# A change to a kernel

A Trainium2 kernel in raw Bass. Each change is traced through the code before it is run; then its result is given, and at the end why.

## The inputs

From the reference program:

~~~python
kernel_name = 'mk_xattn_ffn_d2_seqx_r8_28faa9'
~~~

The reference program's inputs, by name, type and shape:

~~~text
x: float32 [4, 512, 128]
ctx_1024: float32 [4, 77, 128]
mask_BxSxS2_ik0: int32 [4, 512, 77]
L0_xattn_fm_w: float32 [8, 8]
L0_xattn_fm_b: float32 [8]
L0_xattn_fc_w: float32 [128, 256]
L0_xattn_fc_b: float32 [128]
L0_ffn_gate_W: float32 [128, 8]
L0_ffn_W1: float32 [8, 128, 64]
L0_ffn_b1: float32 [8, 64]
L0_ffn_W2: float32 [8, 64, 128]
L0_ffn_b2: float32 [8, 128]
L0_ffn_Ws1: float32 [128, 64]
L0_ffn_bs1: float32 [64]
L0_ffn_Ws2: float32 [64, 128]
L0_ffn_bs2: float32 [128]
L0_ffn_route_scale: float32 []
L1_xattn_Wq: float32 [128, 128]
L1_xattn_bq: float32 [128]
L1_xattn_Wk: float32 [128, 128]
L1_xattn_bk: float32 [128]
L1_xattn_Wv: float32 [128, 128]
L1_xattn_bv: float32 [128]
L1_xattn_Wo: float32 [128, 128]
L1_xattn_bo: float32 [128]
L1_ffn_gate_w: float32 [8, 128]
L1_ffn_gate_up_w: float32 [8, 1024, 128]
L1_ffn_down_w: float32 [8, 128, 512]
~~~

## The kernel

This version passes the check below. Parts that the changes do not touch are left out, as marked.

~~~python
from contextlib import ExitStack
import concourse.bass as bass
from concourse import mybir
F32 = mybir.dt.float32
F32R = mybir.dt.float32r
BF16 = mybir.dt.bfloat16
I32 = mybir.dt.int32
ALU = mybir.AluOpType
ACT = mybir.ActivationFunctionType
AX = mybir.AxisListType
P = 128
NB, SEQ, D = 4, 512, 128
NI = SEQ // P
KEYS = 77
HEADS, HD, FD = 16, 8, 16
GH = 4
NG = HEADS // GH
GK = GH * KEYS
R = P // GH
E0, H0 = 8, 64
E1, F1 = 8, 512
WR = 3
NT = NB * NI
# ... lines 24 to 31 left out
STEPS = NB * NG
# ... lines 33 to 41 left out
    return [(b, n), (b, n + 1)]
TURN_MAX = {NG - 1: 1, 2 * NG - 1: 2, 3 * NG - 2: 3}
# ... lines 44 to 49 stand in the diff
UNROLL = 8
PACK = 6
LOOP0 = 4
LOOP1 = LOOP0 + (NBLK - 1 - LOOP0) // UNROLL * UNROLL
def two_layer_kernel(nc, A, out):
    with ExitStack() as ctx:
        def sem(name):
            return ctx.enter_context(nc.semaphore(name))
        def sb(name, shape, dt=F32, at=ctx):
            return at.enter_context(nc.sbuf_tensor(name, shape, dt))
# ... lines 60 to 66 stand in the diff
        mv = sb("mv", [P, NB, NI, 2])
        rstd = sb("rstd", [P, NB, NI])
# ... lines 69 to 86 stand in the diff
        wT = pack2[:, D:4 * D].rearrange("p (n d) -> p n d", n=3)
        fcT = pack2[:, 4 * D:6 * D].rearrange("p (a d) -> p a d", a=2)
# ... lines 89 to 91 left out
        maskb = mask_i[:, :, :].bitcast(F32)
        keyA = sb("keyA", [P, NB * KEYS])
# ... lines 94 to 107 stand in the diff
        qh = sb("qh", [P, 2, NG, SEQ], F32R, at=l0)
        kst = sb("kst", [P, NG, NB * KEYS + P - KEYS], at=l0)
# ... lines 110 to 114 left out
        pack0 = sb("pack0", [P, P + 2 + GH], at=l0)
# ... lines 116 to 126 left out
        selGt = sb("selGt", [3 * E0, 3, 4 * P], BF16, at=l0)
        rec = sb("rec", [P, 2, NI, GH], at=l0)
        on = sb("on", [P, 2, NI, HEADS * FD], at=l0)
        onT = sb("onT", [P, NI, 2, P], at=l0)
        l0.close()
# ... lines 132 to 139 stand in the diff
        slots = ExitStack()
        b_hot = sb("b_hot", [P, CH * NT, NBLK], BF16, at=slots)
# ... lines 142 to 164 left out
        before = sb("before", [P, E1, E1])
# ... lines 166 to 194 left out
        XT2 = (0, 1, 7, 1)
        XT3 = (5, 5, 5, 1)
        UPT = (2, 3, 0)
        def load_sem(name):
            return sem("ld_" + name)
        ld_x = [load_sem(f"x{b}") for b in range(NB)]
        ld_l0, ld_ctx, ld_w, ld_small, ld_mask = (load_sem(n) for n in ("l0", "ctx", "w", "small", "mask"))
        ld_up = [load_sem(f"up{e}") for e in range(E1)]
        ld_dn = [load_sem(f"dn{e}") for e in range(E1)]
# ... lines 204 to 210 stand in the diff
        pe_fold, dve_fold = sem("pe_fold"), sem("dve_fold")
        dve_mv, dve_xn, pe_xT, xT_ready = sem("dve_mv"), sem("dve_xn"), sem("pe_xT"), sem("act_xT")
        pe_z, act_qs = sem("pe_z"), sem("act_qs")
        pe_max, dve_max, pe_nmT, act_mT = (sem(n) for n in ("pe_max", "dve_max", "pe_nmT", "act_mT"))
        shifted = [[sem(f"shifted{h}{g}") for g in range(NG)] for h in range(2)]
        pe_sc, act_ex, pe_av, act_oT, pe_T, dve_on, pe_onT, act_onT, pe_fc = (
            sem(n) for n in ("pe_sc", "act_ex", "pe_av", "act_oT", "pe_T", "dve_on", "pe_onT", "act_onT", "pe_fc"))
        dve_x = sem("dve_x")
        pe_lg, act_lg, dve_g, pe_gT, dve_gT, pe_G, pe_h, act_h, dve_hg, pe_y = (
            sem(n) for n in ("pe_lg", "act_lg", "dve_g", "pe_gT", "dve_gT", "pe_G", "pe_h", "act_h", "dve_hg", "pe_y"))
        pe_s1, dve_s1, act_s1, pe_pT, act_pT, pe_o1 = (sem(n) for n in ("pe_s1", "dve_s1", "act_s1", "pe_pT", "act_pT", "pe_o1"))
# ... lines 222 to 231 left out
        act_y, dve_y, dve_out = sem("act_y"), sem("dve_y"), sem("dve_out")
# ... lines 233 to 239 left out
        def col(name):
            return A[name].rearrange("(n a) -> n a", a=1)
# ... lines 242 to 248 stand in the diff
            sp.dma_start(x[:, 0, 2:4, :], x_dram[0][:, 2:4, :]).then_inc(ld_x[0], 16)
            sp.dma_start(pack0[:, :], A["pack0"]).then_inc(ld_l0, 16)
            sp.dma_start(ctxT[:, :], A["ctx_1024"]).then_inc(ld_ctx, 16)
            for b in range(1, NB):
# ... lines 253 to 264 stand in the diff
            for g in range(NG):
                sp.wait_ge(act_mT, g + 1)
                sp.dma_start(qs[FD:P:R, 0, g, :], mT0[:, g, :]).then_inc(shifted[0][g], 16)
            for b in range(1, NB):
                sp.wait_ge(act_mT, NG + b)
                for g in range(NG):
                    sp.dma_start(qs[FD:P:R, b, g, :], mT[GH * g:GH * g + GH, b % 2, :]).then_inc(shifted[b % 2][g], 16)
            sp.wait_ge(pe_fc, NB)
            sp.wait_ge(dve_on, STEPS)
            sp.wait_ge(act_onT, NB * NI)
# ... lines 275 to 291 left out
        def wide(ap, *shape):
            return ap.to_broadcast(list(shape))
        @block.gpsimd
        def _(g):
            link = [0]
            def ordered(ins):
                link[0] += 1
                ins.then_inc(pool_const, 1)
                g.wait_ge(pool_const, link[0])
            def band(t, pattern, mult, width, base=0):
                ordered(g.affine_select(out=t, in_=t, compare_op=ALU.is_ge, fill=0.0, base=base,
                                        pattern=pattern, channel_multiplier=mult))
                ordered(g.affine_select(out=t, in_=t, compare_op=ALU.is_ge, fill=0.0, base=width - 1 - base,
                                        pattern=[[-s, n] for s, n in pattern], channel_multiplier=-mult))
            def layernorm_rstd(k, b):
# ... lines 307 to 321 stand in the diff
            ordered(g.memset(neghalf[:, :], -0.5))
            g.memset(Vx[:, :, :], 0.0)
            g.memset(kst[:, :, NB * KEYS:], 0.0).then_inc(pool_zero, 1)
            def spread_keys(b, g0, g1):
                n = g1 - g0
                g.tensor_tensor(kb[:, b, g0:g1, :].bitcast(F32R).rearrange("p g (j k) -> p g j k", j=GH),
                                wide(kst[:, g0:g1, b * KEYS:(b + 1) * KEYS].unsqueeze(2), P, n, GH, KEYS),
                                wide(maskJ[:, :].unsqueeze(1).unsqueeze(3), P, n, GH, KEYS), ALU.mult).then_inc(pool_kb, 1)
# ... lines 330 to 346 left out
            spread_keys(2, 0, NG)
# ... lines 348 to 354 stand in the diff
                round_queries(3, q)
            for part in range(3):
                ordered(g.memset(selGt[:, part, :], 1.0))
# ... lines 358 to 370 stand in the diff
            layernorm_rstd(1, 0)
            layernorm_rstd(1, 1)
            g.wait_ge(dve_fold, 4)
            g.tensor_tensor(maskb[:, :, :].rearrange("p b (i k) -> p b i k", i=NI),
                            maskb[:, :, :].rearrange("p b (i k) -> p b i k", i=NI),
                            wide(keyc[:, :].rearrange("p (b i k) -> p b i k", b=NB, i=1), P, NB, NI, KEYS), ALU.add)\
# ... lines 377 to 386 stand in the diff
                if value is not None:
                    ordered(g.memset(t, value))
# ... lines 389 to 430 left out
        def _(v):
            link = [0]
            def step(ins):
                link[0] += 1
                ins.then_inc(dve_link, 1)
            def settle():
                v.wait_ge(dve_link, link[0])
            def layernorm_stats(b):
                for i in range(NI):
                    step(v.bn_stats(stats[:, b, i, :], x[:, b, i, :]))
                settle()
                for i in range(NI):
                    ins = v.bn_aggr(mv[:, b, i, :], stats[:, b, i, :])
                    if i < NI - 1:
                        step(ins)
                settle()
                ins.then_inc(dve_mv, 1)
            def layernorm_apply(k, b):
                v.wait_ge(pool_rstd, k * NB + b + 1)
                for i in range(NI):
                    v.tensor_scalar(xn[:, b, i, :], x[:, b, i, :], mv[:, b, i, 0:1], rstd[:, b, i:i + 1],
                                    ALU.subtract, ALU.mult).then_inc(dve_xn, 1)
            def first_best(t0, t1, src, best, onehot_):
# ... lines 454 to 466 left out
            def second_best(t0, t1):
                t = slice(t0, t1)
                step(v.scalar_tensor_tensor(out=r_a[:, t, :], in0=r_o1[:, t, :], scalar=-BIG, in1=r_s[:, t, :],
                                            op0=ALU.mult, op1=ALU.add))
                settle()
                first_best(t0, t1, r_a, 2, r_o2)
            def best_weights(t0, t1):
                m, t = r_m, slice(t0, t1)
                step(v.tensor_tensor(m[:, 4, t], m[:, 0, t], m[:, 2, t], ALU.add))
                settle()
                step(v.reciprocal(m[:, 5, t], m[:, 4, t]))
                settle()
                step(v.tensor_tensor(m[:, 0, t], m[:, 0, t], m[:, 5, t], ALU.mult))
                step(v.tensor_tensor(m[:, 2, t], m[:, 2, t], m[:, 5, t], ALU.mult))
                settle()
# ... lines 482 to 488 left out
            def normalise(G):
                b, g = divmod(G, NG)
                v.wait_ge(pe_T, G + 1)
                if b >= 2 and g == 0:
                    v.wait_ge(pe_onT, NI * (b - 1))
                o = bank[7].rearrange("p (i j r) -> p i j r", i=NI, j=GH)
                step(v.reciprocal(rec[:, G % 2, :, :], o[:, :, :, FD]))
                settle()
                v.tensor_tensor(on[:, b % 2, :, GH * FD * g:GH * FD * (g + 1)].rearrange("p i (j f) -> p i j f", j=GH),
                                o[:, :, :, 0:FD], wide(rec[:, G % 2, :, :].unsqueeze(3), P, NI, GH, FD),
                                ALU.mult).then_inc(dve_on, 1)
            def fold(n):
                v.wait_ge(pe_fold, n + 1)
                if n < 2:
                    v.tensor_scalar((KT, VT)[n][:, :], bank[4][:, 0:NB * KEYS], bqkv[:, 1 + n:2 + n], None, ALU.add).then_inc(dve_fold, 1)
# ... lines 504 to 510 stand in the diff
                step(v.tensor_scalar(r_s[:, t, :], r_s[:, t, :], 1.0, None, ALU.add))
                settle()
                step(v.reciprocal(r_s[:, t, :], r_s[:, t, :]))
                settle()
                step(v.tensor_scalar(r_s[:, t, :], r_s[:, t, :], route_scale[:, 0:1], None, ALU.mult))
                settle()
            def gate_parts(t0, t1):
                t, n = slice(t0, t1), t1 - t0
                step(v.tensor_tensor(r_o1[:, t, :], r_o1[:, t, :], wide(r_m[:, 0, t].unsqueeze(2), P, n, E0), ALU.mult))
                step(v.tensor_tensor(r_o2[:, t, :], r_o2[:, t, :], wide(r_m[:, 2, t].unsqueeze(2), P, n, E0), ALU.mult))
# ... lines 521 to 538 stand in the diff
            v.wait_ge(ld_l0, 16)
            v.tensor_tensor(bz[:, :], fmb, sgn, ALU.mult).then_inc(dve_bz, 1)
            v.wait_ge(ld_x[0], 32)
            layernorm_stats(0)
            layernorm_apply(0, 0)
            for b in range(1, 3):
                v.wait_ge(ld_x[b], 16)
                layernorm_stats(b)
            for n in range(NI):
                max_of(0, n)
# ... lines 549 to 555 stand in the diff
                if G >= 2:
                    normalise(G - 2)
# ... lines 558 to 560 left out
                if G == 1:
                    v.wait_ge(ld_x[NB - 1], 16)
                    layernorm_stats(NB - 1)
                if g == 0 and b + 2 < NB:
# ... lines 565 to 620 stand in the diff
                if b >= 2:
# ... lines 622 to 628 left out
                v.scalar_tensor_tensor(out=s, in0=wide(scm[:, b % 2, :].unsqueeze(2), P, NI, KEYS), scalar=-BIG / 2,
                                       in1=s, op0=ALU.max, op1=ALU.subtract).then_inc(dve_s1, 1)
            def low_weights(e):
                for c in range(2):
# ... lines 633 to 635 left out
                    v.tensor_tensor(uplo[:, cols], bank[UPT[c]], uphi[:, cols].bitcast(F32), ALU.subtract).then_inc(dve_upT, 1)
            def attention1_out(b):
                v.wait_ge(pe_o1, b + 1)
# ... lines 639 to 648 stand in the diff
                settle()
                v.wait_ge(dve_x, 2 * NB + b + 1)
# ... lines 651 to 791 left out
        def _(s):
            def copy_xT(k, b, src):
                s.wait_ge(pe_xT, k * NB + b + 1)
                s.activation(xnT[:, b, :], src, ACT.Copy).then_inc(xT_ready, 1)
# ... lines 796 to 808 left out
            def copy_mT0(g):
                s.wait_ge(pe_nmT, g + 1)
                s.activation(mT0[:, g, :], bank[7][0:GH, :], ACT.Copy, scale=-1.0).then_inc(act_mT, 1)
            def copy_mT(b):
                s.wait_ge(pe_nmT, NG + b)
                s.activation(mT[:, b % 2, :], bank[4][0:HEADS, :], ACT.Copy, scale=-1.0).then_inc(act_mT, 1)
            def copy_oT(G):
                s.wait_ge(pe_av, G + 1)
                if G >= 2:
                    s.wait_ge(pe_T, G - 1)
                s.activation(oT[:, G % 2, :], bank[6], ACT.Copy).then_inc(act_oT, 1)
# ... lines 820 to 826 stand in the diff
            keys(NG - 1)
# ... lines 828 to 837 left out
            def gate_exp(part, t0, t1):
                s.wait_ge(pe_lg, part + 1)
# ... lines 840 to 846 stand in the diff
                    queries(b + 2, 0, 2)
# ... lines 848 to 850 left out
                if G < STEPS:
                    for h in range(2):
# ... lines 853 to 858 left out
                        s.activation(ex[0:KEYS, p % RING, :, :], ps[0:KEYS, 2 * h:2 * h + 2, :], ACT.Exp, scale=SCALE).then_inc(act_ex, 1)
# ... lines 860 to 867 left out
                if G in TURN_XN:
# ... lines 869 to 898 stand in the diff
                    s.wait_ge(pe_upT, 3 * e + c + 1)
                    cols = slice((2 * e + c) * SEQ, (2 * e + c + 1) * SEQ)
                    dst = uphi[:, cols] if c < 2 else dnT[:, e * F1:(e + 1) * F1]
                    s.activation(dst, bank[UPT[c]], ACT.Copy).then_inc(act_upT, 1)
# ... lines 903 to 961 left out
        def _(pe):
            def mm(out_, lhsT, rhs, start=True, stop=True):
                return pe.matmul(out_, lhsT, rhs, start=start, stop=stop, skip_group_check=True)
            def transpose_xn(k, b, dst):
                for i in range(NI):
                    pe.wait_ge(dve_xn, (k * NB + b) * NI + i + 1)
                    ins = pe.transpose(dst[:, i * P:(i + 1) * P], xn[:, b, i, :], ident[:, :])
                ins.then_inc(pe_xT, 1)
# ... lines 970 to 1027 left out
            def values(G):
                b, g = divmod(G, NG)
                pe.wait_ge(act_ex, 2 * G + 2)
                if g == 0:
                    pe.wait_ge(act_vx, b + 1)
                if G >= 1:
                    pe.wait_ge(act_oT, G)
                for j in range(GH):
                    ins = mm(bank[6][R * j:R * j + R, :], Vx[:, b, g * P + R * j:g * P + R * j + R],
                             ex[:, (2 * G + j // 2) % RING, j % 2, :])
                ins.then_inc(pe_av, 1)
            def turn_values(G):
                b, g = divmod(G + 2, NG)
                pe.wait_ge(act_oT, G + 1)
                if G >= 1:
                    pe.wait_ge(dve_on, G)
                if G + 1 in TURN_KEYS:
                    pe.wait_ge(act_vx, TURN_KEYS[G + 1] + 1)
                if G + 1 in TURN_XN:
                    pe.wait_ge(xT_ready, TURN_XN[G + 1] + 1)
                if b >= 1 and g == 3:
# ... lines 1049 to 1055 stand in the diff
                ins.then_inc(pe_T, 1)
            def turn_on(b, pair, dst):
                for i in range(2):
                    for a in range(2):
                        at = (2 * i + a) * P
                        ins = pe.transpose(dst[:, at:at + P], on[:, b % 2, 2 * pair + i, a * P:(a + 1) * P], ident[:, :])
# ... lines 1062 to 1071 stand in the diff
                pe.wait_ge(xT_ready, NB + b + 1)
                for i in range(NI):
                    at = (b * NI + i) * E0
                    ins = mm(dst[:, at:at + E0], xnT[:, b, i * P:(i + 1) * P], gate0)
                if last:
                    ins.then_inc(pe_lg, 1)
            def fold(n):
# ... lines 1079 to 1117 left out
                max_job(0, n)
# ... lines 1119 to 1125 stand in the diff
                    queries(b + 2)
                elif G < STEPS:
# ... lines 1128 to 1130 left out
                if G == 0:
                    for n in range(14, HEADS):
# ... lines 1133 to 1141 stand in the diff
                if G in TURN_MAX:
                    turn_max(TURN_MAX[G])
# ... lines 1144 to 1147 left out
                if G in TURN_KEYS:
                    pe.wait_ge(dve_on, G - 1)
                    turn_keys(TURN_KEYS[G], bank[7])
                if G in TURN_XN:
                    if G == 1:
                        pe.wait_ge(act_mT, NG)
                    else:
                        pe.wait_ge(dve_on, G - 1)
                    transpose_xn(0, TURN_XN[G], bank[7])
                if 1 <= b < NB and g >= 2:
                    pe.wait_ge(dve_on, G - 1)
                    turn_on(b - 1, g - 2, bank[7])
                if b >= 2 and g == 0:
                    pe.wait_ge(dve_on, G - 1)
# ... lines 1162 to 1253 stand in the diff
                    pe.wait_ge(dve_s1, b - 1)
                for i in range(NI):
# ... lines 1256 to 1258 left out
            def turn_weights(e):
                pe.wait_ge(ld_up[e], 16)
                pe.wait_ge(ld_dn[e], 16)
                if e == 0:
                    pe.wait_ge(xT_ready, 2 * NB + 1)
# ... lines 1264 to 1301 left out
            def expert_logits(b):
                pe.wait_ge(xT_ready, 3 * NB + b + 1)
                for i in range(NI):
                    at = (b * NI + i) * E1
# ... lines 1306 to 1422 left out
            down(last - 2, last % 2, e[-3])
# ... lines 1424 to 1431 stand in the diff
    pack0 = _np.zeros((NG, GH, HD, P + 2 + GH), _np.float32)
# ... lines 1433 to 1435 left out
    pack0 = pack0.reshape(P, P + 2 + GH)
# ... lines 1437 to 1444 left out
    pack1 = _np.concatenate([
        a["L0_ffn_W1"].transpose(1, 0, 2).reshape(D, E0 * H0), a["L0_ffn_Ws1"], a["L0_ffn_gate_W"],
        a["L0_ffn_W2"].reshape(4, P, D).transpose(1, 0, 2).reshape(P, 4 * D), a["L0_ffn_b1"].reshape(4, P).T], axis=1)
    pack2 = _np.concatenate([
# ... lines 1449 to 1455 stand in the diff
    from concourse import mybir as _mybir
# ... lines 1457 to 1473 left out
~~~

## The check

Each version is built for the chip and then run in the instruction-level simulator with its race detector on. The run must end, and the outputs must be finite and agree with the reference within bounds. A version can fail by a data race, a semaphore race, a deadlock, NaN or inf, wrong values, a read of memory that it has not written, or a refusal by the build. The simulator fills memory that was never written with NaN and refuses most reads of bytes that still belong to an earlier tile.

## Change 1, to the kernel above

~~~diff
--- before.py
+++ after.py
@@ -44,6 +44,9 @@
 TURN_KEYS = {2: 1, NG: 2, 2 * NG + 1: 3}
 TURN_XN = {1: 2, NG + 1: 3}
 EARLY = 2
+GR = 32
+FC_ROW = 3 * E0 + 1
+BR = 3 * GR
 HOT_DVE = 27
 VAL_DVE = 8
 XR = 4
@@ -60,7 +63,6 @@
         ps = ctx.enter_context(nc.psum_tensor("ps", [P, 8, 512], F32))
         bank = [ps[:, i, :] for i in range(8)]
         x = sb("x", [P, NB, NI, D])
-        xb = sb("xb", [P, NB, NI, D])
         xn = sb("xn", [P, NB, NI, D])
         xnT = sb("xnT", [P, NB, SEQ])
         stats = sb("stats", [P, NB, NI, 6])
@@ -69,18 +71,20 @@
         ident = sb("ident", [P, P])
         identb = sb("identb", [P, P], BF16)
         neghalf = sb("neghalf", [P, NI])
-        biases = sb("biases", [P, 3, D])
+        bo = sb("bo", [P, D])
         pack1 = sb("pack1", [P, E0 * H0 + H0 + E0 + 4 * D + 4])
         W1 = pack1[:, 0:E0 * H0]
         Ws1 = pack1[:, E0 * H0:E0 * H0 + H0]
         gate0 = pack1[:, E0 * H0 + H0:E0 * H0 + H0 + E0]
         W2 = pack1[:, E0 * H0 + H0 + E0:E0 * H0 + H0 + E0 + 4 * D].rearrange("p (c d) -> p c d", c=4)
         b1 = pack1[:, E0 * H0 + H0 + E0 + 4 * D:E0 * H0 + H0 + E0 + 4 * D + 4]
-        Ws2 = sb("Ws2", [H0, D])
-        bs1 = sb("bs1", [H0, 1])
-        b2 = sb("b2", [3 * E0, D])
-        b2s = sb("b2s", [3 * E0, 3, D], BF16)
-        b2r = sb("b2r", [3 * E0, D])
+        Ws2 = sb("Ws2", [P, D])
+        bs1 = sb("bs1", [P, 1])
+        b2 = sb("b2", [BR, D])
+        b2p = sb("b2p", [BR, 3, D], BF16)
+        b2s = sb("b2s", [BR, D], BF16)
+        b2r = sb("b2r", [BR, D])
+        onecol = sb("onecol", [BR, 1], BF16)
         route_scale = sb("route_scale", [P, 1])
         pack2 = sb("pack2", [P, 6 * D + E1 + 3])
         wq = pack2[:, 0:D]
@@ -94,14 +98,14 @@
         keyc = sb("keyc", [P, NB * KEYS])
         Vo = sb("Vo", [KEYS, NB, D + 1])
         iota8 = sb("iota8", [P, NT, E0])
-        selG = sb("selG", [3 * E0, 4, P], BF16)
+        selG = sb("selG", [BR, 4, P], BF16)
         r_s = sb("r_s", [P, NT, E0])
         r_a = sb("r_a", [P, NT, E0])
         r_b = sb("r_b", [P, NT, E0])
         r_o1 = sb("r_o1", [P, NT, E0])
         r_o2 = sb("r_o2", [P, NT, E0])
         r_m = sb("r_m", [P, 6, NT])
-        g3 = sb("g3", [P, NT, 3, E0], BF16)
+        g3 = sb("g3", [P, NT, 3, GR], BF16)
         g3r = sb("g3r", [P, NT, E0])
         l0 = ExitStack()
         qs = sb("qs", [P, NB, NG, SEQ], at=l0)
@@ -132,8 +136,8 @@
         mlp = ExitStack()
         hraw = sb("hraw", [P, 2, SEQ], at=mlp)
         hg = sb("hg", [P, 2, 4, SEQ], at=mlp)
-        hs = sb("hs", [H0, 2, SEQ], at=mlp)
-        gT3 = sb("gT3", [3 * E0, NB, SEQ], BF16, at=mlp)
+        hs = sb("hs", [P, 2, SEQ // 2], at=mlp)
+        gT3 = sb("gT3", [BR, NB, SEQ], BF16, at=mlp)
         mlp.close()
         r_hot = sb("r_hot", [P, CH * NT, P], BF16)
         b_val = sb("b_val", [P, CH * NT, 2, NBLK], BF16)
@@ -204,7 +208,7 @@
         stored = sem("stored")
         pool_ident, pool_const, pool_moe, pool_mask, pool_pad, pool_kb = (
             sem("pool_" + n) for n in ("ident", "const", "moe", "mask", "pad", "kb"))
-        pool_xb, pool_rstd = sem("pool_xb"), sem("pool_rstd")
+        pool_rstd, pool_bias = sem("pool_rstd"), sem("pool_bias")
         dve_zero, pool_zero, pool_qh = sem("dve_zero"), sem("pool_zero"), sem("pool_qh")
         dve_link = sem("dve_link")
         dve_bz, pe_kz, act_kst, pe_vt, act_vx = (sem(n) for n in ("dve_bz", "pe_kz", "act_kst", "pe_vt", "act_vx"))
@@ -242,7 +246,7 @@
         def everywhere(name, n=P):
             return A[name].partition_broadcast(n)
         block = ctx.enter_context(nc.Block())
-        N_SMALL = 10
+        N_SMALL = 8
         @block.sync
         def _(sp):
             sp.dma_start(x[:, 0, 0:2, :], x_dram[0][:, 0:2, :]).then_inc(ld_x[0], 16)
@@ -253,12 +257,11 @@
                 sp.dma_start(x[:, b, :, :], x_dram[b]).then_inc(ld_x[b], 16)
             sp.dma_start(pack1[:, :], A["pack1"]).then_inc(ld_small, 16)
             sp.dma_start(pack2[:, :], A["pack2"]).then_inc(ld_w, 16)
-            for n, name in enumerate(("L0_xattn_fc_b", "L0_ffn_bs2", "L1_xattn_bo")):
-                sp.dma_start(biases[:, n, :], everywhere(name)).then_inc(ld_small, 16)
-            sp.dma_start(Ws2[:, :], A["L0_ffn_Ws2"]).then_inc(ld_small, 16)
-            sp.dma_start(bs1[:, :], col("L0_ffn_bs1")).then_inc(ld_small, 16)
-            for t in range(3):
-                sp.dma_start(b2[E0 * t:E0 * t + E0, :], A["L0_ffn_b2"]).then_inc(ld_small, 16)
+            sp.dma_start(bo[:, :], everywhere("L1_xattn_bo")).then_inc(ld_small, 16)
+            for u in range(2):
+                sp.dma_start(Ws2[u * H0:u * H0 + H0, :], A["L0_ffn_Ws2"]).then_inc(ld_small, 16)
+                sp.dma_start(bs1[u * H0:u * H0 + H0, :], col("L0_ffn_bs1")).then_inc(ld_small, 16)
+            sp.dma_start(b2[:, :], A["pack3"]).then_inc(ld_small, 16)
             sp.dma_start(route_scale[:, :], A["L0_ffn_route_scale"].partition_broadcast(P)).then_inc(ld_small, 16)
             for b in range(NB):
                 sp.dma_start(mask_i[:, b, :].rearrange("p (i k) -> p i k", i=NI), mask_dram[b]).then_inc(ld_mask, 16)
@@ -307,15 +310,6 @@
                 g.wait_ge(dve_mv, k * NB + b + 1)
                 ordered(g.tensor_scalar(rstd[:, b, :], mv[:, b, :, 1], EPS, None, ALU.add))
                 g.tensor_tensor(rstd[:, b, :], rstd[:, b, :], neghalf[:, :], ALU.pow).then_inc(pool_rstd, 1)
-            def add_bias(k):
-                for b in range(NB):
-                    if k == 0:
-                        g.wait_ge(ld_x[b], 16)
-                        g.wait_ge(ld_small, 16 * N_SMALL)
-                    else:
-                        g.wait_ge(dve_x, (k - 1) * NB + b + 1)
-                    g.tensor_tensor(xb[:, b, :, :], x[:, b, :, :], wide(biases[:, k:k + 1, :], P, NI, D), ALU.add)\
-                        .then_inc(pool_xb, 1)
             ordered(g.memset(ident[:, :], 1.0))
             band(ident[:, :], [[-1, P]], 1, 1)
             g.tensor_copy(identb[:, :], ident[:, :]).then_inc(pool_ident, 1)
@@ -348,7 +342,6 @@
             for q in range(NG):
                 round_queries(2, q)
             spread_keys(3, 0, NG)
-            add_bias(0)
             ordered(g.iota(iota8[:, :, :], pattern=[[0, NT], [-1, E0]], base=E0, channel_multiplier=0,
                            allow_small_or_imprecise_dtypes=True))
             for q in range(NG):
@@ -358,13 +351,22 @@
                 band(selGt[:, part, :], [[1, 4 * P]], -H0, H0, base=H0 * E0 * part)
             ordered(g.tensor_tensor(selGt[:, 0, :], selGt[:, 0, :], selGt[:, 1, :], ALU.add))
             ordered(g.tensor_tensor(selGt[:, 0, :], selGt[:, 0, :], selGt[:, 2, :], ALU.add))
-            ordered(g.tensor_copy(selG[:, :, :].rearrange("q c r -> q (c r)"), selGt[:, 0, :]))
+            ordered(g.memset(selG[:, :, :], 0.0))
+            ordered(g.tensor_copy(selG[0:3 * E0, :, :].rearrange("q c r -> q (c r)"), selGt[:, 0, :]))
+            ordered(g.memset(g3[:, :, :, :], 0.0))
+            ordered(g.memset(g3[:, :, :, 3 * E0:3 * E0 + 1], 1.0))
             g.wait_ge(ld_small, 16 * N_SMALL)
-            ordered(g.tensor_copy(b2s[:, 0, :], b2[:, :]))
-            ordered(g.tensor_tensor(b2r[:, :], b2[:, :], b2s[:, 0, :], ALU.subtract))
-            ordered(g.tensor_copy(b2s[:, 1, :], b2r[:, :]))
-            ordered(g.tensor_tensor(b2r[:, :], b2r[:, :], b2s[:, 1, :], ALU.subtract))
-            ordered(g.tensor_copy(b2s[:, 2, :], b2r[:, :]))
+            ordered(g.tensor_copy(b2p[:, 0, :], b2[:, :]))
+            ordered(g.tensor_tensor(b2r[:, :], b2[:, :], b2p[:, 0, :], ALU.subtract))
+            ordered(g.tensor_copy(b2p[:, 1, :], b2r[:, :]))
+            ordered(g.tensor_tensor(b2r[:, :], b2r[:, :], b2p[:, 1, :], ALU.subtract))
+            ordered(g.tensor_copy(b2p[:, 2, :], b2r[:, :]))
+            for t in range(3):
+                ordered(g.tensor_copy(b2s[GR * t:GR * t + GR, :], b2p[GR * t:GR * t + GR, t, :]))
+            ordered(g.tensor_tensor(onecol[:, :], identb[0:BR, FC_ROW:FC_ROW + 1],
+                                    identb[0:BR, GR + FC_ROW:GR + FC_ROW + 1], ALU.add))
+            g.tensor_tensor(onecol[:, :], onecol[:, :], identb[0:BR, 2 * GR + FC_ROW:2 * GR + FC_ROW + 1], ALU.add)\
+                .then_inc(pool_bias, 1)
             g.wait_ge(ld_mask, 16 * NB)
             ordered(g.tensor_scalar(maskb[:, :, :], mask_i[:, :, :], 0.0, -BIG, ALU.is_equal, ALU.mult))
             g.memset(Vo[:, :, D:D + 1], 1.0).then_inc(pool_moe, 1)
@@ -377,10 +379,8 @@
                 .then_inc(pool_mask, 1)
             for b in range(2, NB):
                 layernorm_rstd(1, b)
-            add_bias(1)
             for b in range(NB):
                 layernorm_rstd(2, b)
-            add_bias(2)
             for b in range(NB):
                 layernorm_rstd(3, b)
             def const(t, value=None, **iota):
@@ -504,7 +504,9 @@
                 elif n < 4:
                     v.tensor_copy((keyA, keyc)[n - 2][:, :], bank[4][:, 0:NB * KEYS]).then_inc(dve_fold, 1)
                 else:
-                    v.tensor_copy(Vo[:, :, 0:D], bank[4][0:KEYS, :].rearrange("k (b d) -> k b d", b=NB)).then_inc(dve_fold, 1)
+                    v.wait_ge(ld_small, 16 * N_SMALL)
+                    v.tensor_tensor(Vo[:, :, 0:D], bank[4][0:KEYS, :].rearrange("k (b d) -> k b d", b=NB),
+                                    wide(bo[0:KEYS, :].unsqueeze(1), KEYS, NB, D), ALU.add).then_inc(dve_fold, 1)
             def gate_scores(part, t0, t1):
                 t = slice(t0, t1)
                 v.wait_ge(act_lg, part + 1)
@@ -521,18 +523,20 @@
                 settle()
                 step(v.tensor_tensor(g3r[:, t, :], r_o1[:, t, :], r_o2[:, t, :], ALU.add))
                 settle()
-                step(v.tensor_copy(g3[:, t, 0, :], g3r[:, t, :]))
-                settle()
-                step(v.tensor_tensor(g3r[:, t, :], g3r[:, t, :], g3[:, t, 0, :], ALU.subtract))
-                settle()
-                step(v.tensor_copy(g3[:, t, 1, :], g3r[:, t, :]))
-                settle()
-                v.tensor_tensor(g3[:, t, 2, :], g3r[:, t, :], g3[:, t, 1, :], ALU.subtract).then_inc(dve_g, 1)
+                v.wait_ge(pool_moe, 1)
+                step(v.tensor_copy(g3[:, t, 0, 0:E0], g3r[:, t, :]))
+                settle()
+                step(v.tensor_tensor(g3r[:, t, :], g3r[:, t, :], g3[:, t, 0, 0:E0], ALU.subtract))
+                settle()
+                step(v.tensor_copy(g3[:, t, 0, E0:2 * E0], g3r[:, t, :]))
+                settle()
+                step(v.tensor_tensor(g3[:, t, 0, 2 * E0:3 * E0], g3r[:, t, :], g3[:, t, 0, E0:2 * E0], ALU.subtract))
+                settle()
+                v.tensor_copy(g3[:, t, 1:3, 0:3 * E0], wide(g3[:, t, 0:1, 0:3 * E0], P, n, 2, 3 * E0)).then_inc(dve_g, 1)
             def attention_out(b):
                 v.wait_ge(pe_fc, b + 1)
-                v.wait_ge(pool_xb, b + 1)
-                v.tensor_tensor(x[:, b, :, :].rearrange("p i d -> p (i d)"), bank[7 if b < NB - 1 else 0],
-                                xb[:, b, :, :].rearrange("p i d -> p (i d)"), ALU.add).then_inc(dve_x, 1)
+                v.tensor_tensor(x[:, b, :, :].rearrange("p i d -> p (i d)"), bank[0 if b == NB - 2 else 7],
+                                x[:, b, :, :].rearrange("p i d -> p (i d)"), ALU.add).then_inc(dve_x, 1)
                 v.wait_ge(dve_x, b + 1)
                 layernorm_stats(b)
             v.memset(ex[P // 2:P, 0:RING // 2, :, :], 0.0).then_inc(dve_zero, 1)
@@ -549,7 +553,7 @@
             layernorm_apply(0, 1)
             for n in range(NI, HEADS):
                 max_of(0, n)
-            for G in range(STEPS + 2):
+            for G in range(STEPS):
                 b, g = divmod(G, NG)
                 for job in maxima(G, 0):
                     max_of(*job)
@@ -565,56 +569,73 @@
                     layernorm_apply(0, b + 2)
                 if b == NB - 1:
                     fold(g)
-                if G == STEPS:
-                    fold(NG)
-                if b >= 2 and g == 0:
+                if b >= 2 and g == 0 and G < STEPS:
                     attention_out(b - 2)
-                if b >= 2 and g == 1:
+                if b >= 2 and g == 1 and G < STEPS:
                     layernorm_apply(1, b - 2)
-                if G in (STEPS - 2, STEPS):
-                    e = (G - STEPS + 2) // 2
-                    gate_scores(e, e * NI, (e + 1) * NI)
-                    first_best(e * NI, (e + 1) * NI, r_s, 0, r_o1)
-                if G in (STEPS - 1, STEPS + 1):
-                    e = (G - STEPS + 1) // 2
-                    second_best(e * NI, (e + 1) * NI)
-                    best_weights(e * NI, (e + 1) * NI)
-                    gate_parts(e * NI, (e + 1) * NI)
+                if G == STEPS - 3:
+                    gate_scores(0, 0, NI)
+                    first_best(0, NI, r_s, 0, r_o1)
+                if G == STEPS - 2:
+                    second_best(0, NI)
+                    best_weights(0, NI)
+                if G == STEPS - 1:
+                    gate_parts(0, NI)
             def copy_gates(b):
                 v.wait_ge(pe_gT, b + 1)
-                v.tensor_copy(gT3[:, b, :], bank[7].bitcast(BF16)[0:3 * E0, 0:SEQ]).then_inc(dve_gT, 1)
-            for b in range(NB + 1):
-                if b == 1:
-                    layernorm_apply(1, NB - 1)
-                if b < NB:
-                    if b != EARLY:
-                        copy_gates(b)
-                    if b >= 2:
-                        v.wait_ge(pe_y, b - 1)
-                    for c in range(4):
-                        n = 4 * b + c
-                        v.wait_ge(act_h, 5 * b + c + 1)
-                        v.wait_ge(pe_G, n + 1)
-                        v.tensor_tensor(hg[:, b % 2, c, :], hraw[:, n % 2, :], bank[3 + n % 2], ALU.mult).then_inc(dve_hg, 1)
-                        if b == 0 and c == 2:
-                            attention_out(NB - 1)
-                    if b == 1:
-                        tiles = (EARLY * NI, NT)
-                        gate_scores(EARLY, *tiles)
-                        first_best(*tiles, r_s, 0, r_o1)
-                        second_best(*tiles)
-                        best_weights(*tiles)
-                        gate_parts(*tiles)
-                        copy_gates(EARLY)
-                if b >= 1:
-                    v.wait_ge(pe_y, b)
-                    v.wait_ge(pool_xb, NB + b)
-                    v.tensor_tensor(x[:, b - 1, :, :].rearrange("p i d -> p (i d)"), bank[5 + (b - 1) % 2],
-                                    xb[:, b - 1, :, :].rearrange("p i d -> p (i d)"), ALU.add).then_inc(dve_x, 1)
-                    v.wait_ge(dve_x, NB + b)
-                    layernorm_stats(b - 1)
-                if b >= 2:
-                    layernorm_apply(2, b - 2)
+                v.tensor_copy(gT3[:, b, :], bank[7 if b else 5].bitcast(BF16)[0:BR, 0:SEQ]).then_inc(dve_gT, 1)
+            def gated(b, c):
+                n = 4 * b + c
+                if c == 0 and b >= 2:
+                    v.wait_ge(pe_y, b - 1)
+                v.wait_ge(act_h, 5 * b + c + 1)
+                v.wait_ge(pe_G, n + 1)
+                v.tensor_tensor(hg[:, b % 2, c, :], hraw[:, n % 2, :], bank[3 + n % 2], ALU.mult).then_inc(dve_hg, 1)
+            def moe_out(b):
+                v.wait_ge(pe_y, b + 1)
+                xs = x[:, b, :, :].rearrange("p (a i) d -> p a (i d)", a=2)
+                v.tensor_tensor(xs, ps[:, 5:7, 0:2 * D], xs, ALU.add).then_inc(dve_x, 1)
+                v.wait_ge(dve_x, NB + b + 1)
+                layernorm_stats(b)
+            normalise(STEPS - 2)
+            copy_gates(0)
+            fold(NG)
+            normalise(STEPS - 1)
+            gated(0, 0)
+            gated(0, 1)
+            attention_out(2)
+            gated(0, 2)
+            gated(0, 3)
+            layernorm_apply(1, 2)
+            gate_scores(1, NI, 2 * NI)
+            first_best(NI, 2 * NI, r_s, 0, r_o1)
+            attention_out(3)
+            second_best(NI, 2 * NI)
+            best_weights(NI, 2 * NI)
+            gate_parts(NI, 2 * NI)
+            layernorm_apply(1, 3)
+            copy_gates(1)
+            for c in range(4):
+                gated(1, c)
+            late = (EARLY * NI, NT)
+            gate_scores(EARLY, *late)
+            first_best(*late, r_s, 0, r_o1)
+            second_best(*late)
+            best_weights(*late)
+            gate_parts(*late)
+            copy_gates(2)
+            moe_out(0)
+            for c in range(4):
+                gated(2, c)
+            moe_out(1)
+            layernorm_apply(2, 0)
+            copy_gates(3)
+            for c in range(4):
+                gated(3, c)
+            moe_out(2)
+            layernorm_apply(2, 1)
+            moe_out(3)
+            layernorm_apply(2, 2)
             def softmax_shift(b):
                 v.wait_ge(pe_s1, b + 1)
                 v.wait_ge(pool_mask, 1)
@@ -639,10 +660,9 @@
                 o = ps[:, 6:8, 0:2 * (D + 1)].rearrange("p a (i d) -> p a i d", i=2)
                 step(v.reciprocal(srec[:, b % 2, :].rearrange("p (a i) -> p a i", a=2), o[:, :, :, D]))
                 settle()
-                v.wait_ge(pool_xb, 2 * NB + b + 1)
                 for t in range(NI):
                     ins = v.scalar_tensor_tensor(out=x[:, b, t, :], in0=o[:, t // 2, t % 2, 0:D], scalar=srec[:, b % 2, t:t + 1],
-                                                 in1=xb[:, b, t, :], op0=ALU.mult, op1=ALU.add)
+                                                 in1=x[:, b, t, :], op0=ALU.mult, op1=ALU.add)
                     if t < NI - 1:
                         step(ins)
                 ins.then_inc(dve_x, 1)
@@ -820,7 +840,7 @@
             def copy_onT(b, pair):
                 s.wait_ge(pe_onT, b * NI + 2 * pair + 2)
                 s.activation(onT[:, 2 * pair:2 * pair + 2, :, :].rearrange("p i a t -> p (i a t)"),
-                             bank[7 if b < NB - 1 else 0], ACT.Copy).then_inc(act_onT, 2)
+                             bank[7], ACT.Copy).then_inc(act_onT, 2)
             for g in range(NG - 1):
                 keys(g)
             copy_xT(0, 0, bank[0])
@@ -840,7 +860,7 @@
                 s.activation(r_s[:, t0:t1, :],
                              bank[5 if part < EARLY else 0][:, t0 * E0:t1 * E0].rearrange("p (i e) -> p i e", i=t1 - t0),
                              ACT.Exp, scale=-1.0).then_inc(act_lg, 1)
-            for G in range(STEPS + 1):
+            for G in range(STEPS):
                 b, g = divmod(G, NG)
                 turned = g == NG - 1 and b + 2 < NB
                 if turned:
@@ -869,30 +889,37 @@
                     copy_xT(0, TURN_XN[G], bank[7])
                 if 1 <= b < NB and g >= 2:
                     copy_onT(b - 1, g - 2)
-                if b == NB - 1:
-                    if g % 2 == 0:
-                        copy_xT(1, g // 2, bank[5])
-                    else:
-                        gate_exp(g // 2, (g // 2) * NI, (g // 2 + 1) * NI)
+                if G == STEPS - 5:
+                    copy_xT(1, 0, bank[5])
+                if G == STEPS - 4:
+                    gate_exp(0, 0, NI)
+                if G == STEPS - 2:
+                    copy_xT(1, 1, bank[5])
+                if G == STEPS - 1:
+                    gate_exp(1, NI, 2 * NI)
             s.wait_ge(ld_small, 16 * N_SMALL)
+            def gelu0(b, c):
+                n = 5 * b + c
+                s.wait_ge(pe_h, n + 1)
+                if c < 4:
+                    m = 4 * b + c
+                    if m >= 2:
+                        s.wait_ge(dve_hg, m - 1)
+                    s.activation(hraw[:, m % 2, :], bank[1 + n % 2], ACT.Gelu, bias=b1[:, c:c + 1]).then_inc(act_h, 1)
+                else:
+                    if b >= 2:
+                        s.wait_ge(pe_y, b - 1)
+                    s.activation(hs[:, b % 2, :], bank[1 + n % 2][:, 0:SEQ // 2], ACT.Gelu, bias=bs1[:, 0:1]).then_inc(act_h, 1)
             for b in range(NB):
                 for c in range(5):
-                    n = 5 * b + c
-                    s.wait_ge(pe_h, n + 1)
-                    if c < 4:
-                        m = 4 * b + c
-                        if m >= 2:
-                            s.wait_ge(dve_hg, m - 1)
-                        s.activation(hraw[:, m % 2, :], bank[1 + n % 2], ACT.Gelu, bias=b1[:, c:c + 1]).then_inc(act_h, 1)
-                    else:
-                        if b >= 2:
-                            s.wait_ge(pe_y, b - 1)
-                        s.activation(hs[:, b % 2, :], bank[1 + n % 2][0:H0, :], ACT.Gelu, bias=bs1[:, 0:1]).then_inc(act_h, 1)
-                    if b == 0 and c in (1, 2):
-                        copy_onT(NB - 1, c - 1)
+                    gelu0(b, c)
+                    if b == 0 and c == 0:
+                        copy_oT(STEPS - 1)
+                    if b == 0 and c in (2, 3):
+                        copy_onT(NB - 1, c - 2)
                     if b == 1 and c in (0, 1):
                         copy_xT(1, EARLY + c, bank[0])
-                    if b == 1 and c == 2:
+                    if b == 1 and c == 4:
                         gate_exp(EARLY, EARLY * NI, NT)
             def copy_weights(e):
                 for c in range(3):
@@ -1049,7 +1076,7 @@
                     pe.wait_ge(act_onT, NI * (b - 1) + 2)
                 if b >= 2 and g == 0:
                     pe.wait_ge(act_onT, NI * (b - 1))
-                if b >= 2 and g == 1:
+                if 2 <= b < NB and g == 1:
                     pe.wait_ge(dve_x, b - 1)
                 for i in range(NI):
                     ins = pe.transpose(bank[7][:, i * P:(i + 1) * P], oT[:, G % 2, i * P:(i + 1) * P], ident[:, :])
@@ -1062,10 +1089,12 @@
                 ins.then_inc(pe_onT, 2)
             def project(b, dst):
                 pe.wait_ge(ld_w, 16)
+                pe.wait_ge(pool_bias, 1)
                 pe.wait_ge(act_onT, (b + 1) * NI)
                 for i in range(NI):
                     for a in range(2):
-                        ins = mm(dst[:, i * D:(i + 1) * D], onT[:, i, a, :], fcT[:, a, :], a == 0, a == 1)
+                        mm(dst[:, i * D:(i + 1) * D], onT[:, i, a, :], fcT[:, a, :], a == 0, False)
+                    ins = mm(dst[:, i * D:(i + 1) * D], wide(onecol[:, 0:1], BR, P), b2s[:, :], False, True)
                 ins.then_inc(pe_fc, 1)
             def gate_logits(b, last, dst):
                 pe.wait_ge(ld_small, 16 * N_SMALL)
@@ -1119,7 +1148,7 @@
             turn_max0(1)
             for n in range(10, 14):
                 max_job(0, n)
-            for G in range(STEPS + 2):
+            for G in range(STEPS):
                 b, g = divmod(G, NG)
                 turned = g == NG - 1 and b + 2 < NB
                 if turned:
@@ -1133,9 +1162,11 @@
                         max_job(0, n)
                 for job in maxima(G, 0):
                     max_job(*job)
+                if G in (STEPS - 4, STEPS - 1):
+                    gate_logits(0 if G < STEPS - 1 else 1, True, bank[5])
                 if G >= 2:
                     turn_values(G - 2)
-                if 1 <= G <= STEPS:
+                if G >= 1:
                     values(G - 1)
                 for job in maxima(G, 1):
                     max_job(*job)
@@ -1162,92 +1193,114 @@
                     project(b - 2, bank[7])
                 if b == NB - 1:
                     fold(g)
-                    if g == 0:
-                        transpose_xn(1, 0, bank[5])
-                    elif g == 2:
-                        pe.wait_ge(act_lg, 1)
-                        transpose_xn(1, 1, bank[5])
-                    else:
-                        gate_logits(g // 2, True, bank[5])
-                if G == STEPS:
-                    fold(NG)
+                if G == STEPS - 5:
+                    pe.wait_ge(dve_max, HEADS * NB)
+                    transpose_xn(1, 0, bank[5])
+                if G == STEPS - 2:
+                    pe.wait_ge(act_lg, 1)
+                    transpose_xn(1, 1, bank[5])
             def turn_gates(b):
                 pe.wait_ge(dve_g, min(b, EARLY) + 1)
                 if b == 0:
-                    pe.wait_ge(dve_on, STEPS)
+                    pe.wait_ge(act_lg, EARLY)
+                elif b == 1:
+                    pe.wait_ge(dve_x, NB)
                 else:
                     pe.wait_ge(dve_gT, b)
+                dst = bank[7 if b else 5].bitcast(BF16)
                 for i in range(NI):
-                    ins = pe.transpose(bank[7].bitcast(BF16)[0:3 * E0, i * P:(i + 1) * P],
-                                       g3[:, b * NI + i].rearrange("p a e -> p (a e)"), identb[:, :])
+                    ins = pe.transpose(dst[0:BR, i * P:(i + 1) * P],
+                                       g3[:, b * NI + i].rearrange("p t c -> p (t c)"), identb[:, :])
                 ins.then_inc(pe_gT, 1)
             def hidden(b, c):
                 n = 5 * b + c
                 if n >= 2:
                     pe.wait_ge(act_h, n - 1)
                 if c < 4:
-                    mm(bank[1 + n % 2], W1[:, c * P:(c + 1) * P], xnT[:, b, :]).then_inc(pe_h, 1)
+                    ins = mm(bank[1 + n % 2], W1[:, c * P:(c + 1) * P], xnT[:, b, :])
                 else:
-                    mm(bank[1 + n % 2][0:H0, :], Ws1, xnT[:, b, :]).then_inc(pe_h, 1)
+                    for u in range(2):
+                        ins = mm(bank[1 + n % 2][u * H0:u * H0 + H0, 0:SEQ // 2], Ws1,
+                                 xnT[:, b, u * (SEQ // 2):(u + 1) * (SEQ // 2)])
+                ins.then_inc(pe_h, 1)
             def spread_gates(b, c):
                 m = 4 * b + c
                 if c == 0:
                     pe.wait_ge(dve_gT, b + 1)
+                if m == 1:
+                    pe.wait_ge(dve_fold, NG + 1)
                 if m >= 2:
                     pe.wait_ge(dve_hg, m - 1)
                 mm(bank[3 + m % 2], selG[:, c, :], gT3[:, b, :]).then_inc(pe_G, 1)
+            def moe_out(p):
+                pe.wait_ge(dve_hg, 4 * p + 4)
+                pe.wait_ge(act_h, 5 * p + 5)
+                if p >= 1:
+                    pe.wait_ge(dve_x, NB + p)
+                for i in range(NI):
+                    o = bank[5 + i // 2][:, i % 2 * D:(i % 2 + 1) * D]
+                    tok = slice(i * P, (i + 1) * P)
+                    half = slice(i // 2 * H0, i // 2 * H0 + H0)
+                    for c in range(4):
+                        mm(o, hg[:, p % 2, c, tok], W2[:, c, :], c == 0, False)
+                    mm(o, hs[half, p % 2, i % 2 * P:(i % 2 + 1) * P], Ws2[half, :], False, False)
+                    ins = mm(o, gT3[:, p, tok], b2s[:, :], False, True)
+                ins.then_inc(pe_y, 1)
             pe.wait_ge(pool_moe, 1)
             pe.wait_ge(ld_small, 16 * N_SMALL)
             pe.wait_ge(act_ex, 2 * STEPS)
-            pe.wait_ge(act_lg, EARLY)
-            pe.wait_ge(act_oT, STEPS)
-            pe.wait_ge(dve_fold, NG + 1)
-            for b in range(NB + 1):
-                if b < NB:
-                    for c in range(5):
-                        hidden(b, c)
-                        if c == 1:
-                            turn_gates(b)
-                        if c == 2:
-                            spread_gates(b, 0)
-                        if c >= 2:
-                            spread_gates(b, c - 1)
-                        if b == 0 and c in (1, 2):
-                            if c == 1:
-                                pe.wait_ge(dve_on, STEPS)
-                            else:
-                                pe.wait_ge(act_onT, (NB - 1) * NI + 2)
-                            turn_on(NB - 1, c - 1, bank[0])
-                        if b == 0 and c == 3:
-                            project(NB - 1, bank[0])
-                        if b == 1 and c == 0:
-                            pe.wait_ge(dve_x, NB)
-                            transpose_xn(1, EARLY, bank[0])
-                        if b == 1 and c == 1:
-                            pe.wait_ge(xT_ready, NB + EARLY + 1)
-                            transpose_xn(1, NB - 1, bank[0])
-                        if b == 1 and c == 2:
-                            pe.wait_ge(xT_ready, 2 * NB)
-                            for e in range(EARLY, NB):
-                                gate_logits(e, e == NB - 1, bank[0])
-                if b == NB:
-                    pe.wait_ge(act_lg, EARLY + 1)
-                    transpose_xn(2, 0, bank[XT2[0]])
-                if b >= 1:
-                    p = b - 1
-                    pe.wait_ge(dve_hg, 4 * b)
-                    pe.wait_ge(act_h, 5 * b)
-                    if p >= 2:
-                        pe.wait_ge(dve_x, NB + p - 1)
-                    for i in range(NI):
-                        o = bank[5 + p % 2][:, i * D:(i + 1) * D]
-                        tok = slice(i * P, (i + 1) * P)
-                        for c in range(4):
-                            mm(o, hg[:, p % 2, c, tok], W2[:, c, :], c == 0, False)
-                        mm(o, hs[:, p % 2, tok], Ws2[:, :], False, False)
-                        for t in range(3):
-                            ins = mm(o, gT3[:, p, tok], b2s[:, t, :], False, t == 2)
-                    ins.then_inc(pe_y, 1)
+            hidden(0, 0)
+            values(STEPS - 1)
+            turn_values(STEPS - 2)
+            hidden(0, 1)
+            turn_gates(0)
+            fold(NG)
+            turn_values(STEPS - 1)
+            hidden(0, 2)
+            spread_gates(0, 0)
+            pe.wait_ge(act_onT, (NB - 1) * NI)
+            project(NB - 2, bank[0])
+            spread_gates(0, 1)
+            hidden(0, 3)
+            pe.wait_ge(dve_on, STEPS)
+            turn_on(NB - 1, 0, bank[7])
+            spread_gates(0, 2)
+            hidden(0, 4)
+            pe.wait_ge(act_onT, (NB - 1) * NI + 2)
+            turn_on(NB - 1, 1, bank[7])
+            spread_gates(0, 3)
+            project(NB - 1, bank[7])
+            hidden(1, 0)
+            pe.wait_ge(dve_x, NB - 1)
+            transpose_xn(1, EARLY, bank[0])
+            hidden(1, 1)
+            turn_gates(1)
+            hidden(1, 2)
+            pe.wait_ge(xT_ready, NB + EARLY + 1)
+            transpose_xn(1, NB - 1, bank[0])
+            spread_gates(1, 0)
+            spread_gates(1, 1)
+            hidden(1, 3)
+            spread_gates(1, 2)
+            hidden(1, 4)
+            spread_gates(1, 3)
+            pe.wait_ge(xT_ready, 2 * NB)
+            for e in range(EARLY, NB):
+                gate_logits(e, e == NB - 1, bank[0])
+            moe_out(0)
+            for b in range(2, NB):
+                for c in range(5):
+                    hidden(b, c)
+                    if c == 1:
+                        turn_gates(b)
+                    if c == 2:
+                        spread_gates(b, 0)
+                    if c >= 2:
+                        spread_gates(b, c - 1)
+                moe_out(b - 1)
+            pe.wait_ge(act_lg, EARLY + 1)
+            transpose_xn(2, 0, bank[XT2[0]])
+            moe_out(NB - 1)
             def scores1(b):
                 pe.wait_ge(xT_ready, 2 * NB + b + 1)
                 if b >= 2:
@@ -1424,8 +1477,7 @@
             turn_h(last, last % 2)
             down(last - 1, 1 - last % 2, e[-2])
             down(last, last % 2, e[-1])
-_INS = ["x", "ctx_1024", "mask_BxSxS2_ik0", "L0_xattn_fc_b", "L0_ffn_b2", "L0_ffn_Ws2", "L0_ffn_bs1", "L0_ffn_bs2",
-        "L0_ffn_route_scale", "L1_xattn_bo", "L1_ffn_gate_up_w", "L1_ffn_down_w"]
+_INS = ["x", "ctx_1024", "mask_BxSxS2_ik0", "L0_ffn_Ws2", "L0_ffn_bs1", "L0_ffn_route_scale", "L1_xattn_bo", "L1_ffn_gate_up_w", "L1_ffn_down_w"]
 def _packed(a):
     import numpy as _np
     fm_w, fm_b = a["L0_xattn_fm_w"], a["L0_xattn_fm_b"]
@@ -1449,7 +1501,12 @@
         a["L1_xattn_Wq"], a["L1_xattn_Wk"].T, a["L1_xattn_Wv"].T, a["L1_xattn_Wo"].T,
         a["L0_xattn_fc_w"].T.reshape(2, P, D).transpose(1, 0, 2).reshape(P, 2 * D), a["L1_ffn_gate_w"].T,
         a["L1_xattn_bq"][:, None], a["L1_xattn_bk"][:, None], a["L1_xattn_bv"][:, None]], axis=1)
-    return {"pack0": pack0, "pack1": pack1, "pack2": pack2}
+    pack3 = _np.zeros((3, GR, D), _np.float32)
+    for t in range(3):
+        pack3[:, t * E0:t * E0 + E0] = a["L0_ffn_b2"]
+    pack3[:, FC_ROW - 1] = a["L0_ffn_bs2"]
+    pack3[:, FC_ROW] = a["L0_xattn_fc_b"]
+    return {"pack0": pack0, "pack1": pack1, "pack2": pack2, "pack3": pack3.reshape(3 * GR, D)}
 def kernel(**inputs):
     import numpy as _np
     import concourse.bacc as _bacc
~~~

### Trace

1. Hunks in order.
- Constants: GR=32, FC_ROW=25, BR=96.
- SBUF: xb goes; biases becomes bo; Ws2, bs1, hs are folded to 128 partitions; b2, b2s, b2r, selG, gT3 grow to 96 rows; g3 is widened; b2p and onecol are new.
- Semaphores: pool_xb goes, pool_bias comes. N_SMALL is 8.
- SP: new small loads, pack3.
- Pool: add_bias is removed three times; zeroing of selG and g3, the b2s split and onecol with `pool_bias` are added.
- DVE: fold(NG) adds bo; gate_parts replicates; attention_out reads bank 0 for b=2; the tail is a straight schedule.
- ACT: the loop ends at STEPS; gelu0, copy_oT(15) and xT/gate moments move.
- PE: project adds a bias matmul; logits and transposes move; moe_out uses banks 5 and 6; the tail is reordered.
- Host: pack3, shorter _INS.

2. N_SMALL: pack1 1, bo 1, Ws2 2, bs1 2, b2 1, route_scale 1 make 8. The constant matches.

3. Bias arithmetic. b2 rows in each group of 32: 0..23 are b2 three times, 24 is bs2, 25 is fc_b. Group t of b2s takes `b2p[GR*t:GR*t + GR, t, :]`, the t-th bf16 part. g3 group columns are gate parts 0..23, then 1.0 at 24 and 0 at 25. The product gives all gate parts times all b2 parts, plus bs2 once. onecol sums identity columns 25, 57 and 89, so it picks fc_b's three parts. selG is zero past row 23. The values are right, and the zeroing precedes DVE's writes through `v.wait_ge(pool_moe, 1)`.

4. Folding bo into Vo: column D stays 1.0, so dividing by the sum of weights returns bo exactly once. x then serves as in1 in attention1_out. This closes on the algebra.

5. Shared expert. hidden(b,4) writes partitions 0:64 and 64:128 of one bank, which are different column tiles and disjoint quadrants. In moe_out, half 0 goes only to bank 5 and half 1 only to bank 6 (i//2 picks both). Is there a row-tile collision? The Trainium skill's PSUM page names two different row tiles of one tiling mode in one bank and quadrant; here the two 64-row tiles never share a bank.

6. SBUF overlay. mlp takes the bytes where l0 began. hraw 4096 + hg 16384 + hs 2048 + gT3 4096 = 26624 bytes, inside qs (4·4·512·4 = 32768). values(15), oT, on and onT lie past qs. The PE waits `act_ex` for 32 before hidden(0,0), so score readers of qs are finished.

7. Banks in the tail. turn_gates(0) writes bank 5 after act_lg 2. project(2) goes to bank 0, and attention_out(2) reads `bank[0 if b == NB - 2 else 7]`. turn_on(3,0) into bank 7 follows `dve_on` 16. transpose_xn(1,2) into bank 0 waits dve_x 3. spread_gates m=1 into bank 4 waits dve_fold 5. turn_gates(1) into bank 7 waits dve_x 4. moe_out(p) waits dve_x 4+p. All are ordered. onT is rewritten by copy_onT(3,0) only after pe_onT 14, and turn_on(3,0) stands after project(2) on the in-order PE.

8. Tail waits. turn_values(14) is (b,g)=(4,0) and wants act_onT 12, given by copy_onT(2,1) at G=15. copy_oT(15) comes after gelu0(0,0), whose hidden(0,0) precedes values(15). copy_gates(0) wants turn_gates(0), which wants dve_g 1 from G=15. No cycle here.

9. Now the new wait in project: `pe.wait_ge(pool_bias, 1)`. First use: PE loop, b=2, g=0, so G=8, `project(b - 2, bank[7])`. Who raises pool_bias? Pool, after spread_keys(3), iota, `for q in range(NG): round_queries(3, q)`, then the selGt work, the b2 split and onecol. So Pool must finish all of round_queries(3, ·) before the PE may pass G=8.

10. What does round_queries(3) need? Its body is left out. Around it: max rows of batch b reach qs by SP: `sp.wait_ge(act_mT, NG + b)` then a DMA into `qs[FD:P:R, b, g, :]` raising `shifted[b % 2][g]`. qh is the F32R rounded copy of the queries, and kb, its partner, is also written as F32R. The maximum rows only matter if they are in the copied queries, so rounding batch 3 has to follow shifted[1][g] for b=3.

11. When can that come? act_mT = 7 comes from copy_mT(3), which waits `pe_nmT` NG+3, raised by turn_max(3). `TURN_MAX = {3: 1, 7: 2, 10: 3}`, so turn_max(3) is on the PE queue at G=10, after project(0) at G=8. Batch 2's maximum is turned at G=7, so round_queries(2) is safe.

12. The chain: PE at G=8 waits pool_bias; Pool stands in round_queries(3,0) on shifted for batch 3; SP waits act_mT 7; ACT waits pe_nmT 7; the PE would give it at G=10. That is a closed cycle on every schedule. Before the change DVE's wait at G=8 in attention_out(0) was for pool_xb, and add_bias(0) stood ahead of round_queries(3), so that wait did not close it.

13. Could the wait be in PE scores rather than in Pool? Then qh would be copied before the maximum row arrives, and the DMA into qs would serve nothing for an F32R product out of qh. The unseen body leaves some doubt, but the data flow points one way.

14. Weighing: arithmetic, counts, banks and tail order all close. The moved dependence at G=8 is met first and does not rest on timing. The forecast is a hang: PE at project(0), Pool at round_queries(3), ACT and SP behind them.

Verdict before the run: it deadlocks (chance of passing: 20 in 100).

### Result

The version passed the check. It also gave the right result on a Trainium2 chip.

## Why change 1 passed

A near version failed with a data race:

~~~text
PsumBankConflict: PSUM bank conflict (core 0): PE WRITE(ps) and the earlier PE WRITE(ps) both use PSUM bank 5, partitions 0-31, and nothing orders them: the earlier instruction is PE instruction #513 and engine PE is only synchronized with PE instructions through #489. PSUM collision: two Tensor Engine matmuls from different row tiles (stationary operands at SBUF partitions 0 and 64, tiling mode 64x128) write the same PSUM bank quadrant (partitions 0-127 and 0-127) without ordering. The PE array runs different row tiles of one tiling mode concurrently; on trn2 this is NRT error 1004 (PSUM_COLLISION) at 4 or more fp32 columns per matmul and silently wrong sums at 1-2 columns.
[cut]
~~~

From that version to this one:

~~~diff
--- before.py
+++ after.py
@@ -594,6 +594,6 @@
             def moe_out(b):
                 v.wait_ge(pe_y, b + 1)
-                v.tensor_tensor(x[:, b, :, :].rearrange("p i d -> p (i d)"), bank[5 + b % 2],
-                                x[:, b, :, :].rearrange("p i d -> p (i d)"), ALU.add).then_inc(dve_x, 1)
+                xs = x[:, b, :, :].rearrange("p (a i) d -> p a (i d)", a=2)
+                v.tensor_tensor(xs, ps[:, 5:7, 0:2 * D], xs, ALU.add).then_inc(dve_x, 1)
                 v.wait_ge(dve_x, NB + b + 1)
                 layernorm_stats(b)
@@ -1236,8 +1236,8 @@
                 pe.wait_ge(dve_hg, 4 * p + 4)
                 pe.wait_ge(act_h, 5 * p + 5)
-                if p >= 2:
-                    pe.wait_ge(dve_x, NB + p - 1)
+                if p >= 1:
+                    pe.wait_ge(dve_x, NB + p)
                 for i in range(NI):
-                    o = bank[5 + p % 2][:, i * D:(i + 1) * D]
+                    o = bank[5 + i // 2][:, i % 2 * D:(i % 2 + 1) * D]
                     tok = slice(i * P, (i + 1) * P)
                     half = slice(i // 2 * H0, i // 2 * H0 + H0)
~~~

The most fragile place is PE `moe_out`. The shared expert's stationary operand is `hs[half, ...]`, on partitions 0-63 for tokens i = 0, 1 and 64-127 for i = 2, 3, so these are different row tiles. `o = bank[5 + i // 2]` uses the same `i // 2` as `half`: of these two row tiles, bank 5 receives only the one at 0 and bank 6 only the one at 64. The near version had `bank[5 + p % 2]`, so both tiles wrote one bank. Its message names exactly this: PE writes to bank 5 with stationary operands at partitions 0 and 64, tiling mode 64x128, unordered. The rule is in the message and in the Trainium skill's PSUM page: TensorE queue order does not keep different row tiles of one tiling mode apart in one bank and quadrant.

Splitting by bank means every batch reuses both banks, so the wait also had to tighten. `pe.wait_ge(dve_x, NB + p)` for p >= 1 makes batch p wait until DVE has added batch p-1; the near version's `NB + p - 1` for p >= 2 sufficed with alternating banks. DVE reads 256 columns from each bank through `ps[:, 5:7, 0:2 * D]`, matched to x viewed as "p a (i d)", so token order is kept. The chip run was right as well.

The trace in hindsight. Step 9 is true: `pe.wait_ge(pool_bias, 1)` does put all of `round_queries(3, q)` ahead of the PE at G=8. Step 10 went wrong: it assumes that `round_queries(3, q)` waits for batch 3's maximum rows. The place of `turn_max(3)` in step 11 is right, but its remark on `round_queries(2)` and the cycle of step 12 rest on that assumption. Printed code points the other way: those rows go by DMA into `qs`, not `qh`. `spread_keys` builds F32R `kb` with four heads of keys along the free axis, the layout a free-axis maximum needs. The rounded queries therefore likely feed the maximum jobs and precede `turn_max(3)`. Their source, `queries(b + 2)` for batch 3, is issued at G=7, before `project(0)` at G=8. Step 13 saw this doubt and dismissed it.

Step 12 is right that the old wait for `pool_xb` at G=8 did not close the cycle, but it stops there. `layernorm_apply(1, 0)` wants `layernorm_rstd(1, 0)` at G=9, ahead of G=10, and that stood behind `round_queries(3, q)` in the old code too, so the assumed wait would have held DVE at G=9 until `turn_max(3)` at G=10 even before the change.

Step 7 says `moe_out(p)` waits dve_x 4+p; for p=0 there is no such wait. `dve_hg` 4 covers bank 5 there, and `act_oT` 16 in `turn_values(15)` covers bank 6. Step 5 closed the real risk correctly.

To carry over. When a change folds a matmul operand onto both partition halves, check that row tiles of one tiling mode do not write one PSUM bank and quadrant without a wait or an explicit drain between them, and that the bank-reuse wait matches the new rotation. Before declaring a cycle through a helper, establish from its operands whether it produces or consumes the value at issue.
